# Cross-attention and feed-forward block followed by RWKV-style time and channel mixing

A Trainium2 kernel in raw Bass, and a series of changes to it. Each change is traced through the code, then its result is given.

The kernel handles eight batches in a hardware loop of `OUTER` = 4 trips on every engine, with `UNROLL` = 2 batches interleaved stage by stage. Each of the two has its own copy of the working SBUF buffers and its own four PSUM banks, and some buffers are shared over time: `xin`, `zsum`, `dev` and `devsq` are parts of `v_rep`, and `kv` is `v_rep` itself. The sync engine loads inputs, spills and restacks the bf16 parts of Q and K, replicates the values and stores `yo`; the tensor, scalar, vector and gpsimd engines compute the stages between. Order comes from counting semaphores: `after` waits for the compute increments of a given batch, `landed` for all increments of its DMAs, and `Chain` makes an engine wait for its own previous result. The `Chain.end` assertion requires the number of links written to equal the number that the wait targets assume.

## The inputs

The reference program's inputs, by name, type and shape:

~~~text
x: float32 [8, 128, 256]
ctx_2048: float32 [8, 128, 256]
L0_xattn_Wq: float32 [128, 128]
L0_xattn_Wk: float32 [128, 128]
L0_xattn_Wv: float32 [128, 128]
L0_xattn_Wo: float32 [128, 128]
L0_xattn_ln_q_g: float32 [128]
L0_xattn_ln_q_b: float32 [128]
L0_xattn_ln_kv_g: float32 [128]
L0_xattn_ln_kv_b: float32 [128]
L0_xattn_ffn_ln_g: float32 [128]
L0_xattn_ffn_ln_b: float32 [128]
L0_xattn_W1: float32 [128, 256]
L0_xattn_b1: float32 [256]
L0_xattn_W2: float32 [256, 128]
L0_xattn_b2: float32 [128]
L1_xattn_ln1_w: float32 [256]
L1_xattn_ln1_b: float32 [256]
L1_xattn_ln2_w: float32 [256]
L1_xattn_ln2_b: float32 [256]
L1_xattn_maa_x: float32 [256]
L1_xattn_maa_w1: float32 [256, 160]
L1_xattn_maa_w2: float32 [5, 32, 256]
L1_xattn_maa_stack: float32 [5, 256]
L1_xattn_time_decay: float32 [256]
L1_xattn_decay_w1: float32 [256, 64]
L1_xattn_decay_w2: float32 [64, 256]
L1_xattn_faaaa: float32 [32, 8]
L1_xattn_Wr: float32 [256, 256]
L1_xattn_Wk: float32 [256, 256]
L1_xattn_Wv: float32 [256, 256]
L1_xattn_Wg: float32 [256, 256]
L1_xattn_Wo: float32 [256, 256]
L1_xattn_gn_w: float32 [256]
L1_xattn_gn_b: float32 [256]
L1_xattn_ffn_maa_k: float32 [256]
L1_xattn_ffn_maa_r: float32 [256]
L1_xattn_ffn_Wk: float32 [256, 256]
L1_xattn_ffn_Wr: float32 [256, 256]
L1_xattn_ffn_Wv: float32 [256, 256]
~~~

## The kernel

This version passes the check below.

~~~python
from contextlib import ExitStack
import math
import numpy as np
import concourse.bass as bass
from concourse import mybir
F32 = mybir.dt.float32
BF16 = mybir.dt.bfloat16
ALU = mybir.AluOpType
ACT = mybir.ActivationFunctionType
AX = mybir.AxisListType
B, C, T = 8, 128, 256
H0, D0 = 16, 8
NT = C
E = T
H1, S1 = 32, 8
NM = 32
ND = 64
EPS = 1e-5
UNROLL = 2
SCORE_SCALE = 1.0 / math.sqrt(D0)
Q_PARTS = (0, 0, 1, 1, 0, 2)
K_PARTS = (0, 1, 0, 1, 2, 0)
SCORE_ROWS = len(Q_PARTS) * D0
GUARD_ROWS = SCORE_ROWS + 2
MIX_K, MIX_W, MIX_V, MIX_R, MIX_G = range(5)
VEC_NAMES = ["ln_q_g", "ln_q_b", "ln_kv_g", "ln_kv_b", "ffn_g", "ffn_b", "b1_0", "b1_1", "b2"]
VEC_NAMES += [f"{n}_{h}" for n in ("ln1_w", "ln1_b", "ln2_w", "ln2_b", "maa_x", "stack0", "stack1", "stack2", "stack3",
                                   "stack4", "decay", "faaaa", "gn_w", "gn_b", "ffn_k", "ffn_r") for h in range(2)]
VEC = {n: j for j, n in enumerate(VEC_NAMES)}
NVEC = len(VEC_NAMES)
WEIGHTS = [("center", C), ("ident", C), ("Wq", C), ("Wk", C), ("Wv", C), ("W1", 2 * C), ("W2", 2 * C),
           ("maa_w1", 2 * 160), ("maa_w2", E), ("decay_w1", 2 * ND),
           ("WrT", 2 * E), ("WkT", 2 * E), ("WvT", 2 * E), ("WgT", 2 * E), ("WoT", 2 * E),
           ("FkT", 2 * E), ("FrT", 2 * E), ("FvT", 2 * E), ("heads", 16), ("mean", 1), ("Wo", 2 * C),
           ("maa_w2_last", E), ("decay_w2", E)]
WCOL = {}
_at = 0
for _n, _w in WEIGHTS:
    WCOL[_n] = (_at, _w)
    _at += _w
NW = _at
def build(nc, x, ctx_in, weights, vecs, pos, vones, first, out):
    with ExitStack() as stack:
        def sb(name, shape, dt=F32):
            return stack.enter_context(nc.sbuf_tensor(name, shape, dt))
        def sem(name):
            return stack.enter_context(nc.semaphore(name))
        U = range(UNROLL)
        W = sb("W", [128, NW])
        vec = sb("vec", [128, NVEC])
        pe_tab = sb("pe_tab", [128, T])
        ident_bf = sb("ident_bf", [128, 128], BF16)
        stacks = nc.dram_tensor("stacks", (UNROLL, 2, H0, SCORE_ROWS, T), BF16, kind="Internal").ap()
        values = nc.dram_tensor("values", (UNROLL, 2, 128, NT), F32, kind="Internal").ap()
        def w(name, a=0, n=None):
            c, width = WCOL[name]
            return W[:, c + a:c + a + (n if n is not None else width - a)]
        def v(name):
            return vec[:, VEC[name]:VEC[name] + 1]
        def per(name, shape, dt=F32):
            return [sb(f"{name}{u}", shape, dt) for u in U]
        v_rep = per("v_rep", [128, 2, S1, NT])
        xin, zsum, dev, devsq = [[v_rep[u][:, a, 4 * b:4 * b + 4, :].rearrange("p (s q) t -> p s (q t)", s=2) for u in U]
                                 for a in range(2) for b in range(2)]
        var0 = per("var0", [128, 4])
        rstd0 = per("rstd0", [128, 4])
        nrm = devsq
        qn = per("qn", [128, T])
        kvn = per("kvn", [128, T])
        parts = per("parts", [128, 3, 2, T], BF16)
        left = zsum
        q_stack = per("q_stack", [128, H0 // 2, T], BF16)
        k_stack = per("k_stack", [128, H0 // 2, T], BF16)
        v_pad = per("v_pad", [128, 2, H0, 128])
        top = per("top", [128, 2, H0])
        guard = per("guard", [128, 2, 2, H0], BF16)
        guard_t = per("guard_t", [2 * H0, T], BF16)
        rden = per("rden", [64, 2, T])
        ctxn = per("ctxn", [64, 2, T])
        res = per("res", [128, T])
        fdev = per("fdev", [128, T])
        fdevsq = per("fdevsq", [128, T])
        fvar = per("fvar", [128, 2])
        frstd = per("frstd", [128, 2])
        fn1 = per("fn1", [128, T])
        fn = per("fn", [128, T])
        hid = per("hid", [128, 2, T])
        x1 = per("x1", [128, E])
        prev = per("prev", [128, 2, 2])
        s0 = per("s0", [128, 2, S1])
        stats = per("stats", [128, 2])
        mv = per("mv", [128, 1])
        rs1 = per("rs1", [128, 1])
        xh = per("xh", [128, E])
        xd = per("xd", [128, E])
        xt = per("xt", [128, 2, NT + 1])
        sx = per("sx", [128, 2, NT])
        xx = per("xx", [128, 2, NT])
        th = per("th", [128, 2, NT])
        mix = per("mix", [128, 5, 2, NT])
        mixed = mix
        rk = per("rk", [128, 2, 2, NT])
        vt = per("vt", [128, 2, NT])
        dec1 = per("dec1", [ND, NT])
        dec2 = per("dec2", [128, 2, NT])
        dec = per("dec", [128, 2, NT])
        kv = v_rep
        st = per("st", [128, 2, S1, NT])
        probs = [[st[u][:, j, 0:4, :].rearrange("p (a b) t -> p a (b t)", a=2) for j in range(2)] for u in U]
        rst = st
        ruk = per("ruk", [128, 2, NT])
        csum = per("csum", [128, H1])
        att = per("att", [128, E])
        att2 = per("att2", [128, E])
        attsq = per("attsq", [128, E])
        hsum = per("hsum", [128, H1])
        hvar = per("hvar", [128, H1])
        hrs = per("hrs", [128, H1])
        gate = per("gate", [128, 2, NT])
        gate2 = per("gate2", [128, 2, NT])
        ag = per("ag", [128, 2, NT])
        ag2 = per("ag2", [128, 2, NT])
        x2 = per("x2", [128, E])
        kk = per("kk", [128, 2, NT])
        kk2 = per("kk2", [128, 2, NT])
        rr = per("rr", [128, E])
        rr2 = per("rr2", [128, E])
        y = xd
        yo = per("yo", [128, E])
        epsc = sb("epsc", [128, 1])
        mhalf = sb("mhalf", [128, H1])
        bank = [[stack.enter_context(nc.psum_tensor(f"bank{u}_{j}", [128, 512], F32)) for j in range(4)] for u in U]
        s_const = sem("s_const")
        s_setup = sem("s_setup")
        names = ("zsum centred devs var vareps rstd spread qkvn q_k v_done parts v_padded scored top "
                 "guard guard_T guard_c scoreT probs_ready pv ctxn wo res fcentred fdevs fvar fvareps frstd fspread "
                 "fn ffn1 gelu ffn2 x1 mv1 rstd1 xh1 xh1_T xx1 maa1 tanh1 maa2 mixed rkv rk_sb v_sb gd dec1 dec2 dec2_p dec "
                 "kv st rst_low rst_high ruk att hsum1 hvareps hrs attn attn_T gexp ag wo1 x2 mv2 rstd2 xh2 xh2_T xkr "
                 "ffk ffr rexp kk ffv done").split()
        S = {n: sem("s_" + n) for n in names}
        S.update({(n, u): sem(f"s_{n}{u}") for n in ("x_in", "prev_in", "stacked", "guard_in", "v_rep", "spilled", "v_out", "out_done") for u in U})
        def landed(eng, name, i, u, dmas=1):
            eng.wait_ge(S[name, u], i * (16 * dmas) + 16 * dmas)
        def after(eng, name, i, u, per_batch=1, upto=None):
            n = per_batch if upto is None else upto
            eng.wait_ge(S[name], i * (UNROLL * per_batch) + u * per_batch + n)
        block = stack.enter_context(nc.Block())
        OUTER = B // UNROLL
        class Chain:
            def __init__(self, eng, name, i, each):
                self.eng, self.i, self.each, self.n = eng, i, each, 0
                self.sem = chain_sems[name]
            def link(self, ins):
                self.n += 1
                ins.then_inc(self.sem, 1)
                self.eng.wait_ge(self.sem, self.i * self.each + self.n)
            def end(self):
                assert self.n == self.each, (self.n, self.each)
        chain_sems = {n: sem("s_chain_" + n) for n in ("dve", "act", "pool")}
        @block.sync
        def _(sp):
            sp.dma_start(W[:, :], weights).then_inc(s_const, 16)
            sp.dma_start(vec[:, :], vecs).then_inc(s_const, 16)
            sp.dma_start(pe_tab[:, :], pos).then_inc(s_const, 16)
            for u in U:
                sp.dma_start(v_pad[u][:, :, :, :], vones).then_inc(s_const, 16)
            with sp.Fori(0, OUTER) as i:
                for u in U:
                    b = i * UNROLL + u
                    sp.wait_ge(S["done"], i * UNROLL)
                    xb = x[bass.ds(b, 1), :, :].rearrange("a c t -> (a c) t")
                    cb = ctx_in[bass.ds(b, 1), :, :].rearrange("a c t -> (a c) t")
                    sp.dma_start(xin[u][:, 0, :], xb).then_inc(S["x_in", u], 16)
                    sp.dma_start(xin[u][:, 1, :], cb).then_inc(S["x_in", u], 16)
                    sp.dma_start(prev[u][:, :, :].rearrange("p h r -> p (h r)"),
                                 first[bass.ds(b, 1), :, 0:4].rearrange("a p n -> (a p) n")).then_inc(S["prev_in", u], 16)
                    sp.dma_start(s0[u][:, :, :].rearrange("p h d -> p (h d)"),
                                 first[bass.ds(b, 1), :, 4:20].rearrange("a p n -> (a p) n")).then_inc(S["prev_in", u], 16)
                for u in U:
                    if u == 0:
                        sp.wait_ge(s_setup, 3 + UNROLL)
                    after(sp, "parts", i, u)
                    for side, which in enumerate((Q_PARTS, K_PARTS)):
                        for r, part in enumerate(which):
                            sp.dma_start(stacks[u, side].rearrange("h (r d) t -> r h d t", d=D0)[r], parts[u][:, part, side, :]
                                         ).then_inc(S["spilled", u], 16)
                for u in U:
                    landed(sp, "spilled", i, u, 12)
                    for side, dst in enumerate((q_stack, k_stack)):
                        for e in range(2):
                            sp.dma_start(dst[u][64 * e:64 * e + SCORE_ROWS, :, :],
                                         stacks[u, side].rearrange("(g e) r t -> e r g t", e=2)[e]).then_inc(S["stacked", u], 16)
                for u in U:
                    after(sp, "guard_c", i, u)
                    for part in range(2):
                        for e in range(2):
                            row = 64 * e + SCORE_ROWS + part
                            sp.dma_start(q_stack[u][row:row + 1, :, :], guard_t[u][part * H0 + e:part * H0 + H0:2, :]
                                         ).then_inc(S["guard_in", u], 16)
                for u in U:
                    after(sp, "v_sb", i, u)
                    sp.dma_start(values[u].rearrange("h p t -> p h t"), vt[u][:, :, :]).then_inc(S["v_out", u], 16)
                for u in U:
                    landed(sp, "v_out", i, u)
                    for h in range(2):
                        sp.dma_start(v_rep[u][:, h, :, :], values[u, h].rearrange("(g d) t -> g (d t)", d=S1)[:, None, :]
                                     .broadcast_to([16, S1, S1 * NT])).then_inc(S["v_rep", u], 16)
                for u in U:
                    b = i * UNROLL + u
                    after(sp, "done", i, u)
                    sp.dma_start(out[bass.ds(b, 1), :, :].rearrange("a l e -> (a l) e"), yo[u][:, :]).then_inc(S["out_done", u], 16)
            for u in U:
                sp.wait_ge(S["out_done", u], 16 * OUTER)
        @block.tensor
        def _(pe):
            pe.wait_ge(s_const, 16 * (3 + UNROLL))
            pe.wait_ge(s_setup, 3 + UNROLL)
            ident = w("ident")
            with pe.Fori(0, OUTER) as i:
                def each(stage):
                    for u in U:
                        stage(u, bank[u])
                def centre(u, bk):
                    after(pe, "zsum", i, u)
                    pe.matmul(bk[0][:, :], w("center"), zsum[u][:, :, :].rearrange("p a t -> p (a t)"), start=True, stop=True).then_inc(S["centred"], 1)
                each(centre)
                def variance(u, bk):
                    after(pe, "devs", i, u, 2)
                    for j in range(4):
                        mm = pe.matmul(bk[1][:, j:j + 1], devsq[u][:, j // 2, (j % 2) * 128:(j % 2) * 128 + 128],
                                       w("mean"), start=True, stop=True)
                    mm.then_inc(S["var"], 1)
                each(variance)
                def spread(u, bk):
                    after(pe, "rstd", i, u)
                    for j in range(4):
                        mm = pe.matmul(bk[2][:, j * 128:(j + 1) * 128], rstd0[u][:, j:j + 1].broadcast_to([128, 128]), ident,
                                       start=True, stop=True)
                    mm.then_inc(S["spread"], 1)
                each(spread)
                def project(u, bk):
                    after(pe, "qkvn", i, u)
                    pe.matmul(bk[0][:, 0:T], w("Wq"), qn[u][:, :], start=True, stop=True)
                    pe.matmul(bk[0][:, T:2 * T], w("Wk"), kvn[u][:, :], start=True, stop=True).then_inc(S["q_k"], 1)
                    for j in range(2):
                        mm = pe.matmul(bk[1][:, j * 128:(j + 1) * 128], kvn[u][:, j * 128:(j + 1) * 128], w("Wv"),
                                       start=True, stop=True)
                    mm.then_inc(S["v_done"], 1)
                each(project)
                def scores(u, bk, h):
                    if h == 0:
                        landed(pe, "stacked", i, u, 4)
                    if h >= 2:
                        after(pe, "top", i, u, H0, h - 1)
                    e = 64 * (h % 2)
                    for j in range(2):
                        mm = pe.matmul(bk[2 + h % 2][:, j * T:(j + 1) * T],
                                       q_stack[u][e:e + SCORE_ROWS, h // 2, j * 128:(j + 1) * 128],
                                       k_stack[u][e:e + SCORE_ROWS, h // 2, :], start=True, stop=True)
                    mm.then_inc(S["scored"], 1)
                for u in U:
                    for h in range(H0):
                        scores(u, bank[u], h)
                def guard_turn(u, bk):
                    after(pe, "guard", i, u)
                    for j in range(2):
                        mm = pe.matmul(bk[0][0:2 * H0, j * 128:(j + 1) * 128], guard[u][:, j, :, :].rearrange("p a h -> p (a h)"),
                                       ident_bf[:, :], start=True, stop=True)
                    mm.then_inc(S["guard_T"], 1)
                each(guard_turn)
                def scores_t(u, bk, h):
                    if h == 0:
                        landed(pe, "guard_in", i, u, 4)
                        after(pe, "top", i, u, H0)
                    if h >= 2:
                        after(pe, "probs_ready", i, u, H0, h - 1)
                    e = 64 * (h % 2)
                    for j in range(2):
                        mm = pe.matmul(bk[2 + h % 2][:, j * T:(j + 1) * T],
                                       k_stack[u][e:e + GUARD_ROWS, h // 2, j * 128:(j + 1) * 128],
                                       q_stack[u][e:e + GUARD_ROWS, h // 2, :], start=True, stop=True)
                    mm.then_inc(S["scoreT"], 1)
                def weigh(u, bk, h):
                    if h == 0:
                        after(pe, "v_padded", i, u)
                    after(pe, "probs_ready", i, u, H0, h + 1)
                    half = h // 8
                    for j in range(2):
                        mm = pe.matmul(bk[1][:, half * T:(half + 1) * T], v_pad[u][:, j, h, :], probs[u][h % 2][:, j, :],
                                       start=(h % 8 == 0 and j == 0), stop=(h % 8 == 7 and j == 1))
                    mm.then_inc(S["pv"], 1)
                for u in U:
                    for h in range(H0 + 1):
                        if h < H0:
                            scores_t(u, bank[u], h)
                        if h > 0:
                            weigh(u, bank[u], h - 1)
                def wo(u, bk):
                    after(pe, "ctxn", i, u)
                    for half in range(2):
                        mm = pe.matmul(bk[0][:, 0:T], w("Wo", half * C, C)[0:64, :], ctxn[u][:, half, :], start=half == 0, stop=half == 1)
                    mm.then_inc(S["wo"], 1)
                each(wo)
                def fcentre(u, bk):
                    after(pe, "res", i, u)
                    pe.matmul(bk[2][:, 0:T], w("center"), res[u][:, :], start=True, stop=True).then_inc(S["fcentred"], 1)
                each(fcentre)
                def fvariance(u, bk):
                    after(pe, "fdevs", i, u, 2)
                    for j in range(2):
                        mm = pe.matmul(bk[3][:, j:j + 1], fdevsq[u][:, j * 128:(j + 1) * 128], w("mean"), start=True, stop=True)
                    mm.then_inc(S["fvar"], 1)
                each(fvariance)
                def fspread(u, bk):
                    after(pe, "frstd", i, u)
                    for j in range(2):
                        mm = pe.matmul(bk[2][:, j * 128:(j + 1) * 128], frstd[u][:, j:j + 1].broadcast_to([128, 128]), ident,
                                       start=True, stop=True)
                    mm.then_inc(S["fspread"], 1)
                each(fspread)
                def ffn1(u, bk):
                    after(pe, "fn", i, u)
                    for m in range(2):
                        mm = pe.matmul(bk[0][:, m * T:(m + 1) * T], w("W1", m * 128, 128), fn[u][:, :], start=True, stop=True)
                    mm.then_inc(S["ffn1"], 1)
                each(ffn1)
                def ffn2(u, bk):
                    after(pe, "gelu", i, u)
                    for m in range(2):
                        mm = pe.matmul(bk[1][:, 0:T], w("W2", m * 128, 128), hid[u][:, m, :], start=m == 0, stop=m == 1)
                    mm.then_inc(S["ffn2"], 1)
                each(ffn2)
                def turn1(u, bk):
                    after(pe, "xh1", i, u)
                    for h in range(2):
                        mm = pe.transpose(bk[2][:, h * 128:(h + 1) * 128], xh[u][:, h * 128:(h + 1) * 128], ident)
                    mm.then_inc(S["xh1_T"], 1)
                each(turn1)
                def maa1(u, bk):
                    after(pe, "xx1", i, u)
                    for m, n in ((0, 128), (1, 32)):
                        for h in range(2):
                            mm = pe.matmul(bk[3][0:n, m * 128:(m + 1) * 128], w("maa_w1", h * 160 + m * 128, n), xx[u][:, h, :],
                                           start=h == 0, stop=h == 1)
                    mm.then_inc(S["maa1"], 1)
                each(maa1)
                def maa2(u, bk):
                    after(pe, "tanh1", i, u, 2)
                    for g in range(5):
                        for h in range(2):
                            p0 = 32 * g if g < 4 else 0
                            wt = w("maa_w2" if g < 4 else "maa_w2_last", h * 128, 128)[p0:p0 + 32, :]
                            col = (g // 4) * 256 + h * 128
                            mm = pe.matmul(bk[g % 4][:, col:col + 128], wt, th[u][p0:p0 + 32, g // 4, :], start=True, stop=True)
                    mm.then_inc(S["maa2"], 1)
                each(maa2)
                def channelwise(dst, name, src):
                    for m in range(2):
                        for h in range(2):
                            mm = pe.matmul(dst[:, m * 128:(m + 1) * 128], w(name, h * E + m * 128, 128), src[:, h, :],
                                           start=h == 0, stop=h == 1)
                    return mm
                def tokenwise(dst, name, src):
                    for h in range(2):
                        mm = pe.matmul(dst, src[:, h, :], w(name, h * E, E), start=h == 0, stop=h == 1)
                    return mm
                def rkv(u, bk):
                    after(pe, "mixed", i, u)
                    channelwise(bk[0][:, 0:E], "WvT", mixed[u][:, MIX_V]).then_inc(S["rkv"], 1)
                    channelwise(bk[3][:, 0:E], "WrT", mixed[u][:, MIX_R])
                    channelwise(bk[3][:, E:2 * E], "WkT", mixed[u][:, MIX_K]).then_inc(S["rkv"], 1)
                    for h in range(2):
                        mm = pe.matmul(bk[2][0:ND, 0:NT], w("decay_w1", h * ND, ND), mixed[u][:, MIX_W, h, :], start=h == 0, stop=h == 1)
                    mm.then_inc(S["gd"], 1)
                    channelwise(bk[1][:, 0:E], "WgT", mixed[u][:, MIX_G]).then_inc(S["gd"], 1)
                each(rkv)
                def decay(u, bk):
                    after(pe, "dec1", i, u)
                    for m in range(2):
                        mm = pe.matmul(bk[2][:, 256 + m * 128:256 + (m + 1) * 128], w("decay_w2", m * 128, 128)[0:ND, :], dec1[u][:, :],
                                       start=True, stop=True)
                    mm.then_inc(S["dec2_p"], 1)
                    after(pe, "v_sb", i, u)
                    tokenwise(bk[0][:, 0:E], "WvT", mixed[u][:, MIX_V]).then_inc(S["dec2_p"], 1)
                each(decay)
                def attend(u, bk):
                    after(pe, "ruk", i, u)
                    for h in range(2):
                        pe.matmul(bk[3][:, 256 + h * 16:256 + h * 16 + 16], ruk[u][:, h, :], w("heads"), start=True, stop=True)
                    after(pe, "rst_low", i, u)
                    after(pe, "rst_high", i, u)
                    for h in range(2):
                        for d in range(S1):
                            mm = pe.matmul(bk[3][:, (h * S1 + d) * 16:(h * S1 + d + 1) * 16], rst[u][:, h, d, :], w("heads"),
                                           start=True, stop=True)
                    mm.then_inc(S["att"], 1)
                each(attend)
                def turn_att(u, bk):
                    after(pe, "attn", i, u)
                    for h in range(2):
                        mm = pe.transpose(bk[2][:, h * 128:(h + 1) * 128], att[u][:, h * 128:(h + 1) * 128], ident)
                    mm.then_inc(S["attn_T"], 1)
                each(turn_att)
                def wo1(u, bk):
                    after(pe, "ag", i, u)
                    tokenwise(bk[0][:, 0:E], "WoT", ag2[u]).then_inc(S["wo1"], 1)
                each(wo1)
                def turn2(u, bk):
                    after(pe, "xh2", i, u)
                    for h in range(2):
                        mm = pe.transpose(bk[2][:, h * 128:(h + 1) * 128], xh[u][:, h * 128:(h + 1) * 128], ident)
                    mm.then_inc(S["xh2_T"], 1)
                each(turn2)
                def ff_in(u, bk):
                    after(pe, "xkr", i, u)
                    channelwise(bk[3][:, 0:E], "FkT", mixed[u][:, 0]).then_inc(S["ffk"], 1)
                    tokenwise(bk[0][:, 0:E], "FrT", mixed[u][:, 1]).then_inc(S["ffr"], 1)
                each(ff_in)
                def ff_out(u, bk):
                    after(pe, "kk", i, u)
                    tokenwise(bk[1][:, 0:E], "FvT", kk2[u]).then_inc(S["ffv"], 1)
                each(ff_out)
        @block.scalar
        def _(act):
            act.wait_ge(s_const, 16 * (3 + UNROLL))
            with act.Fori(0, OUTER) as i:
                ch = Chain(act, "act", i, 5 * UNROLL)
                for u in U:
                    after(act, "centred", i, u)
                    act.activation(dev[u][:, :, :], bank[u][0][:, :], ACT.Copy).then_inc(S["devs"], 1)
                    act.activation(devsq[u][:, :, :], bank[u][0][:, :], ACT.Square).then_inc(S["devs"], 1)
                for u in U:
                    after(act, "v_done", i, u)
                    for j in range(2):
                        for s in range(2):
                            ins = act.activation(diag(v_pad[u], j, s), bank[u][1][:, j * 128 + s * 64:j * 128 + s * 64 + 64]
                                                 .rearrange("p (g d) -> p g d", d=D0), ACT.Copy)
                    ins.then_inc(S["v_padded"], 1)
                for u in U:
                    after(act, "guard_T", i, u)
                    act.activation(guard_t[u][:, :], bank[u][0][0:2 * H0, 0:T], ACT.Copy).then_inc(S["guard_c"], 1)
                for u in U:
                    for h in range(H0):
                        after(act, "scoreT", i, u, H0, h + 1)
                        if h >= 2:
                            after(act, "pv", i, u, H0, h - 1)
                        act.activation(probs[u][h % 2][:, :, :], bank[u][2 + h % 2][:, :], ACT.Exp,
                                       scale=SCORE_SCALE).then_inc(S["probs_ready"], 1)
                for u in U:
                    after(act, "fcentred", i, u)
                    act.activation(fdev[u][:, :], bank[u][2][:, 0:T], ACT.Copy).then_inc(S["fdevs"], 1)
                    act.activation(fdevsq[u][:, :], bank[u][2][:, 0:T], ACT.Square).then_inc(S["fdevs"], 1)
                for u in U:
                    after(act, "ffn1", i, u)
                    for m in range(2):
                        ins = act.activation(hid[u][:, m, :], bank[u][0][:, m * T:(m + 1) * T], ACT.Gelu, bias=v(f"b1_{m}"))
                    ins.then_inc(S["gelu"], 1)
                for u in U:
                    after(act, "maa1", i, u)
                    act.activation(th[u][:, 0, :], bank[u][3][:, 0:128], ACT.Tanh).then_inc(S["tanh1"], 1)
                    act.activation(th[u][0:32, 1, :], bank[u][3][0:32, 128:256], ACT.Tanh).then_inc(S["tanh1"], 1)
                for u in U:
                    after(act, "rkv", i, u, 2, 1)
                    act.activation(vt[u][:, :, :], bank[u][0][:, 0:E], ACT.Copy).then_inc(S["v_sb"], 1)
                    after(act, "rkv", i, u, 2)
                    act.activation(rk[u][:, :, :, :], bank[u][3][:, :], ACT.Copy).then_inc(S["rk_sb"], 1)
                    after(act, "gd", i, u, 2, 1)
                    act.activation(dec1[u][:, :], bank[u][2][0:ND, 0:NT], ACT.Tanh).then_inc(S["dec1"], 1)
                for u in U:
                    after(act, "dec2_p", i, u, 2, 1)
                    for m in range(2):
                        ch.link(act.activation(dec2[u][:, m, :], bank[u][2][:, 256 + m * 128:256 + (m + 1) * 128], ACT.Exp, bias=v(f"decay_{m}")))
                    act.activation(dec[u][:, :, :], dec2[u][:, :, :], ACT.Exp, scale=-1.0).then_inc(S["dec"], 1)
                    after(act, "gd", i, u, 2)
                    ch.link(act.activation(gate2[u][:, :, :], bank[u][1][:, 0:E], ACT.Copy))
                    act.activation(gate[u][:, :, :], bank[u][1][:, 0:E], ACT.Exp, scale=-1.0).then_inc(S["gexp"], 1)
                for u in U:
                    after(act, "ffk", i, u)
                    ch.link(act.activation(kk[u][:, :, :], bank[u][3][:, 0:E], ACT.Relu))
                    act.activation(kk2[u][:, :, :], kk[u][:, :, :], ACT.Square).then_inc(S["kk"], 1)
                    after(act, "ffr", i, u)
                    ch.link(act.activation(rr[u][:, :], bank[u][0][:, 0:E], ACT.Exp, scale=-1.0))
                    act.activation(rr2[u][:, :], rr[u][:, :], ACT.Copy, bias=1.0).then_inc(S["rexp"], 1)
                ch.end()
        @block.gpsimd
        def _(pool):
            pool.memset(mhalf[:, :], -0.5).then_inc(s_setup, 1)
            pool.memset(epsc[:, :], EPS).then_inc(s_setup, 1)
            for u in U:
                pool.memset(k_stack[u][:, :, :], 1.0).then_inc(s_setup, 1)
            pool.wait_ge(s_const, 16 * (3 + UNROLL))
            pool.tensor_copy(ident_bf[:, :], w("ident")).then_inc(s_setup, 1)
            pool.wait_ge(s_setup, 3 + UNROLL)
            with pool.Fori(0, OUTER) as i:
                for u in U:
                    landed(pool, "x_in", i, u, 2)
                    pool.tensor_tensor(zsum[u][:, :, :], xin[u][:, :, :], pe_tab[:, None, :].broadcast_to([128, 2, T]), ALU.add).then_inc(S["zsum"], 1)
                for u in U:
                    after(pool, "vareps", i, u)
                    pool.tensor_tensor(rstd0[u][:, :], var0[u][:, :], mhalf[:, 0:4], ALU.pow).then_inc(S["rstd"], 1)
                for u in U:
                    after(pool, "fvareps", i, u)
                    pool.tensor_tensor(frstd[u][:, :], fvar[u][:, :], mhalf[:, 0:2], ALU.pow).then_inc(S["frstd"], 1)
                for u in U:
                    after(pool, "mv1", i, u)
                    pool.tensor_tensor(rs1[u][:, :], mv[u][:, :], mhalf[:, 0:1], ALU.pow).then_inc(S["rstd1"], 1)
                for u in U:
                    landed(pool, "v_rep", i, u, 2)
                    after(pool, "rk_sb", i, u)
                    for h in range(2):
                        ins = pool.tensor_tensor(kv[u][:, h, :, :], v_rep[u][:, h, :, :], rk[u][:, 1, h, None, :].broadcast_to([128, S1, NT]), ALU.mult)
                    ins.then_inc(S["kv"], 1)
                for u in U:
                    after(pool, "st", i, u, 2, 1)
                    pool.tensor_tensor(rst[u][:, 0, :, :], st[u][:, 0, :, :], rk[u][:, 0, 0, None, :].broadcast_to([128, S1, NT]), ALU.mult).then_inc(S["rst_low"], 1)
                for u in U:
                    after(pool, "hvareps", i, u)
                    pool.tensor_tensor(hrs[u][:, :], hvar[u][:, :], mhalf[:, :], ALU.pow).then_inc(S["hrs"], 1)
                for u in U:
                    after(pool, "mv2", i, u)
                    pool.tensor_tensor(rs1[u][:, :], mv[u][:, :], mhalf[:, 0:1], ALU.pow).then_inc(S["rstd2"], 1)
        @block.vector
        def _(dve):
            dve.wait_ge(s_const, 16 * (3 + UNROLL))
            with dve.Fori(0, OUTER) as i:
                ch = Chain(dve, "dve", i, DVE_LINKS * UNROLL)
                for u in U:
                    after(dve, "var", i, u)
                    dve.tensor_scalar(var0[u][:, :], bank[u][1][:, 0:4], EPS, None, ALU.add).then_inc(S["vareps"], 1)
                for u in U:
                    after(dve, "spread", i, u)
                    ch.link(dve.tensor_tensor(nrm[u][:, :, :], bank[u][2][:, :].rearrange("p (a t) -> p a t", a=2), dev[u][:, :, :], ALU.mult))
                    dve.tensor_scalar(qn[u][:, :], nrm[u][:, 0, :], v("ln_q_g"), v("ln_q_b"), ALU.mult, ALU.add)
                    dve.tensor_scalar(kvn[u][:, :], nrm[u][:, 1, :], v("ln_kv_g"), v("ln_kv_b"), ALU.mult, ALU.add).then_inc(S["qkvn"], 1)
                for u in U:
                    after(dve, "q_k", i, u)
                    flat = lambda a: a.rearrange("p s t -> p (s t)")
                    ch.link(dve.tensor_copy(flat(parts[u][:, 0]), bank[u][0][:, :]))
                    ch.link(dve.tensor_tensor(flat(left[u][:, :, :]), bank[u][0][:, :], flat(parts[u][:, 0]), ALU.subtract))
                    ch.link(dve.tensor_copy(flat(parts[u][:, 1]), flat(left[u][:, :, :])))
                    dve.tensor_tensor(flat(parts[u][:, 2]), flat(left[u][:, :, :]), flat(parts[u][:, 1]), ALU.subtract).then_inc(S["parts"], 1)
                for u in U:
                    for h in range(H0):
                        after(dve, "scored", i, u, H0, h + 1)
                        dve.tensor_reduce(top[u][:, :, h], bank[u][2 + h % 2][:, :].rearrange("p (a t) -> p a t", a=2), AX.X, ALU.max
                                          ).then_inc(S["top"], 1)
                    after(dve, "top", i, u, H0)
                    ch.link(dve.tensor_scalar(guard[u][:, :, 0, :], top[u][:, :, :], -1.0, None, ALU.mult))
                    dve.scalar_tensor_tensor(out=guard[u][:, :, 1, :], in0=top[u][:, :, :], scalar=-1.0, in1=guard[u][:, :, 0, :],
                                             op0=ALU.mult, op1=ALU.subtract).then_inc(S["guard"], 1)
                for u in U:
                    after(dve, "pv", i, u, H0)
                    flat = lambda a: a.rearrange("p s t -> p (s t)")
                    ch.link(dve.reciprocal(flat(rden[u][:, :, :]), bank[u][1][64:128, :]))
                    dve.tensor_tensor(flat(ctxn[u][:, :, :]), bank[u][1][0:64, :], flat(rden[u][:, :, :]), ALU.mult).then_inc(S["ctxn"], 1)
                for u in U:
                    after(dve, "wo", i, u)
                    dve.tensor_tensor(res[u][:, :], bank[u][0][:, 0:T], qn[u][:, :], ALU.add).then_inc(S["res"], 1)
                for u in U:
                    after(dve, "fvar", i, u)
                    dve.tensor_scalar(fvar[u][:, :], bank[u][3][:, 0:2], EPS, None, ALU.add).then_inc(S["fvareps"], 1)
                for u in U:
                    after(dve, "fspread", i, u)
                    ch.link(dve.tensor_tensor(fn1[u][:, :], bank[u][2][:, 0:T], fdev[u][:, :], ALU.mult))
                    dve.tensor_scalar(fn[u][:, :], fn1[u][:, :], v("ffn_g"), v("ffn_b"), ALU.mult, ALU.add).then_inc(S["fn"], 1)
                def token_norm(u, src, mv_name):
                    ch.link(dve.tensor_reduce(stats[u][:, 0:1], src[u][:, :], AX.X, ALU.add))
                    ch.link(dve.scalar_tensor_tensor(out=xd[u][:, :], in0=stats[u][:, 0:1].broadcast_to([128, E]), scalar=-1.0 / E, in1=src[u][:, :],
                                                     op0=ALU.mult, op1=ALU.add))
                    ch.link(dve.tensor_tensor(att[u][:, :], xd[u][:, :], xd[u][:, :], ALU.mult))
                    ch.link(dve.tensor_reduce(stats[u][:, 1:2], att[u][:, :], AX.X, ALU.add))
                    dve.tensor_scalar(mv[u][:, :], stats[u][:, 1:2], 1.0 / E, EPS, ALU.mult, ALU.add).then_inc(S[mv_name], 1)
                def shift(u, g, b_, row):
                    src = bank[u][2]
                    dve.tensor_copy(xt[u][:, :, 0], prev[u][:, :, row])
                    for h in range(2):
                        ins = dve.tensor_scalar(xt[u][:, h, 1:NT + 1], src[:, h * 128:(h + 1) * 128], v(f"{g}_{h}"), v(f"{b_}_{h}"), ALU.mult, ALU.add)
                    ch.link(ins)
                    ch.link(dve.tensor_tensor(sx[u][:, :, :], xt[u][:, :, 0:NT], xt[u][:, :, 1:NT + 1], ALU.subtract))
                for u in U:
                    after(dve, "ffn2", i, u)
                    ch.link(dve.scalar_tensor_tensor(out=x1[u][:, :], in0=bank[u][1][:, 0:T], scalar=v("b2"), in1=res[u][:, :],
                                                     op0=ALU.add, op1=ALU.add))
                    token_norm(u, x1, "mv1")
                for u in U:
                    after(dve, "rstd1", i, u)
                    dve.tensor_scalar(xh[u][:, :], xd[u][:, :], rs1[u][:, :], None, ALU.mult).then_inc(S["xh1"], 1)
                for u in U:
                    after(dve, "xh1_T", i, u)
                    landed(dve, "prev_in", i, u, 2)
                    shift(u, "ln1_w", "ln1_b", 1)
                    for h in range(2):
                        ins = dve.scalar_tensor_tensor(out=xx[u][:, h, :], in0=sx[u][:, h, :], scalar=v(f"maa_x_{h}"), in1=xt[u][:, h, 1:NT + 1],
                                                       op0=ALU.mult, op1=ALU.add)
                    ins.then_inc(S["xx1"], 1)
                for u in U:
                    after(dve, "maa2", i, u)
                    for g in range(5):
                        for h in range(2):
                            col = (g // 4) * 256 + h * 128
                            ins = dve.scalar_tensor_tensor(out=mix[u][:, g, h, :], in0=bank[u][g % 4][:, col:col + 128], scalar=v(f"stack{g}_{h}"),
                                                           in1=sx[u][:, h, :], op0=ALU.add, op1=ALU.mult)
                    ch.link(ins)
                    for h in range(2):
                        ins = dve.tensor_tensor(mixed[u][:, :, h, :], mix[u][:, :, h, :], xt[u][:, h, None, 1:NT + 1].broadcast_to([128, 5, NT]), ALU.add)
                    ins.then_inc(S["mixed"], 1)
                for u in U:
                    after(dve, "rk_sb", i, u)
                    for h in range(2):
                        ins = dve.scalar_tensor_tensor(out=ruk[u][:, h, :], in0=rk[u][:, 0, h, :], scalar=v(f"faaaa_{h}"), in1=rk[u][:, 1, h, :],
                                                       op0=ALU.mult, op1=ALU.mult)
                    ins.then_inc(S["ruk"], 1)
                for u in U:
                    after(dve, "kv", i, u)
                    after(dve, "dec", i, u)
                    for h in range(2):
                        dve.tensor_copy(st[u][:, h, :, 0], s0[u][:, h, :])
                        for d in range(S1):
                            ins = dve.tensor_tensor_scan(st[u][:, h, d, 1:NT], dec[u][:, h, 0:NT - 1], kv[u][:, h, d, 0:NT - 1],
                                                         s0[u][:, h, d:d + 1], ALU.mult, ALU.add)
                        ins.then_inc(S["st"], 1)
                    after(dve, "st", i, u, 2)
                    dve.tensor_tensor(rst[u][:, 1, :, :], st[u][:, 1, :, :], rk[u][:, 0, 1, None, :].broadcast_to([128, S1, NT]), ALU.mult).then_inc(S["rst_high"], 1)
                for u in U:
                    after(dve, "att", i, u)
                    ch.link(dve.tensor_copy(csum[u][:, :], bank[u][3][:, 256:256 + H1]))
                    hd = lambda a: a[:, :].rearrange("p (h d) -> p h d", d=S1)
                    bc = lambda a: a[:, :, None].broadcast_to([128, H1, S1])
                    after(dve, "dec2_p", i, u, 2)
                    ch.link(dve.tensor_tensor(hd(att2[u]), bank[u][0][:, 0:E].rearrange("p (h d) -> p h d", d=S1), bc(csum[u]), ALU.mult))
                    for h in range(2):
                        ins = dve.tensor_tensor(att[u][:, h * 128:(h + 1) * 128].rearrange("p (g d) -> p g d", d=S1),
                                                bank[u][3][:, h * 128:(h + 1) * 128].rearrange("p (d g) -> p g d", g=16),
                                                att2[u][:, h * 128:(h + 1) * 128].rearrange("p (g d) -> p g d", d=S1), ALU.add)
                    ch.link(ins)
                    ch.link(dve.tensor_reduce(hsum[u][:, :], hd(att[u]), AX.X, ALU.add))
                    ch.link(dve.scalar_tensor_tensor(out=hd(att2[u]), in0=bc(hsum[u]), scalar=-1.0 / S1, in1=hd(att[u]), op0=ALU.mult, op1=ALU.add))
                    ch.link(dve.tensor_tensor(attsq[u][:, :], att2[u][:, :], att2[u][:, :], ALU.mult))
                    ch.link(dve.tensor_reduce(hvar[u][:, :], hd(attsq[u]), AX.X, ALU.add))
                    dve.tensor_scalar(hvar[u][:, :], hvar[u][:, :], 1.0 / S1, EPS, ALU.mult, ALU.add).then_inc(S["hvareps"], 1)
                for u in U:
                    hd = lambda a: a[:, :].rearrange("p (h d) -> p h d", d=S1)
                    after(dve, "hrs", i, u)
                    dve.tensor_tensor(hd(att[u]), hd(att2[u]), hrs[u][:, :, None].broadcast_to([128, H1, S1]), ALU.mult).then_inc(S["attn"], 1)
                for u in U:
                    after(dve, "gexp", i, u)
                    ch.link(dve.tensor_scalar(gate[u][:, :, :], gate[u][:, :, :], 1.0, None, ALU.add))
                    ch.link(dve.reciprocal(gate[u][:, :, :], gate[u][:, :, :]))
                    ch.link(dve.tensor_tensor(gate2[u][:, :, :], gate2[u][:, :, :], gate[u][:, :, :], ALU.mult))
                    after(dve, "attn_T", i, u)
                    for h in range(2):
                        ins = dve.tensor_scalar(ag[u][:, h, :], bank[u][2][:, h * 128:(h + 1) * 128], v(f"gn_w_{h}"), v(f"gn_b_{h}"), ALU.mult, ALU.add)
                    ch.link(ins)
                    dve.tensor_tensor(ag2[u][:, :, :], ag[u][:, :, :], gate2[u][:, :, :], ALU.mult).then_inc(S["ag"], 1)
                for u in U:
                    after(dve, "wo1", i, u)
                    ch.link(dve.tensor_tensor(x2[u][:, :], bank[u][0][:, 0:E], x1[u][:, :], ALU.add))
                    token_norm(u, x2, "mv2")
                for u in U:
                    after(dve, "rstd2", i, u)
                    dve.tensor_scalar(xh[u][:, :], xd[u][:, :], rs1[u][:, :], None, ALU.mult).then_inc(S["xh2"], 1)
                for u in U:
                    after(dve, "xh2_T", i, u)
                    shift(u, "ln2_w", "ln2_b", 0)
                    for m, name in enumerate(("ffn_k", "ffn_r")):
                        for h in range(2):
                            ins = dve.scalar_tensor_tensor(out=mixed[u][:, m, h, :], in0=sx[u][:, h, :], scalar=v(f"{name}_{h}"),
                                                           in1=xt[u][:, h, 1:NT + 1], op0=ALU.mult, op1=ALU.add)
                    ins.then_inc(S["xkr"], 1)
                for u in U:
                    after(dve, "rexp", i, u)
                    ch.link(dve.reciprocal(rr[u][:, :], rr2[u][:, :]))
                    after(dve, "ffv", i, u)
                    ch.link(dve.tensor_tensor(y[u][:, :], bank[u][1][:, 0:E], rr[u][:, :], ALU.mult))
                    dve.wait_ge(S["out_done", u], i * 16)
                    dve.tensor_tensor(yo[u][:, :], y[u][:, :], x2[u][:, :], ALU.add).then_inc(S["done"], 1)
                ch.end()
DVE_LINKS = 35
def diag(v_pad, j, s):
    ap = v_pad[:, j, s * 8:(s + 1) * 8, 0:D0]
    dims = [list(d) for d in ap.ap]
    dims[1][0] += D0
    return bass.AP(tensor=ap.tensor, offset=ap.offset, ap=dims)
def kernel(**inputs):
    import concourse.bacc as bacc
    from concourse.bass_utils import run_bass_kernel_spmd as run
    f = {k: np.asarray(a) for k, a in inputs.items()}
    L0 = {k[len("L0_xattn_"):]: a for k, a in f.items() if k.startswith("L0_")}
    L1 = {k[len("L1_xattn_"):]: a for k, a in f.items() if k.startswith("L1_")}
    def tiles(a, k=128):
        n = a.shape[0] // k
        return np.ascontiguousarray(a.reshape(n, k, -1).transpose(1, 0, 2)).reshape(k, -1)
    W = np.zeros((128, NW), np.float32)
    def put(name, a):
        c, width = WCOL[name]
        assert a.shape[1] == width, (name, a.shape, width)
        W[:a.shape[0], c:c + width] = a
    eye = np.eye(128, dtype=np.float32)
    put("center", eye - np.float32(1.0 / C))
    put("ident", eye)
    put("mean", np.full((128, 1), 1.0 / C, np.float32))
    put("heads", (np.arange(128)[:, None] // S1 == np.arange(16)[None, :]).astype(np.float32))
    for n in ("Wq", "Wk", "Wv"):
        put(n, L0[n])
    put("W1", L0["W1"])
    put("W2", tiles(L0["W2"]))
    put("Wo", tiles(L0["Wo"], 64))
    put("maa_w1", tiles(L1["maa_w1"]))
    put("maa_w2", L1["maa_w2"][:4].reshape(128, E))
    put("maa_w2_last", L1["maa_w2"][4])
    put("decay_w1", tiles(L1["decay_w1"]))
    put("decay_w2", L1["decay_w2"])
    for n in ("Wr", "Wk", "Wv", "Wg", "Wo"):
        put(n + "T", tiles(L1[n].T))
    for n, m in (("Fk", "ffn_Wk"), ("Fr", "ffn_Wr"), ("Fv", "ffn_Wv")):
        put(n + "T", tiles(L1[m].T))
    V = np.zeros((128, NVEC), np.float32)
    cols = {"ln_q_g": L0["ln_q_g"], "ln_q_b": L0["ln_q_b"], "ln_kv_g": L0["ln_kv_g"], "ln_kv_b": L0["ln_kv_b"],
            "ffn_g": L0["ffn_ln_g"], "ffn_b": L0["ffn_ln_b"], "b1": L0["b1"], "b2": L0["b2"]}
    two = {"ln1_w": "ln1_w", "ln1_b": "ln1_b", "ln2_w": "ln2_w", "ln2_b": "ln2_b", "maa_x": "maa_x", "decay": "time_decay",
           "faaaa": "faaaa", "gn_w": "gn_w", "gn_b": "gn_b", "ffn_k": "ffn_maa_k", "ffn_r": "ffn_maa_r"}
    cols.update({n: L1[m].reshape(-1) for n, m in two.items()})
    cols.update({f"stack{g}": L1["maa_stack"][g] for g in range(5)})
    for n, a in cols.items():
        if a.size == 128:
            V[:, VEC[n]] = a
        else:
            for h in range(2):
                V[:, VEC[f"{n}_{h}"]] = a[h * 128:(h + 1) * 128]
    ang = np.arange(T, dtype=np.float32)[:, None] * np.exp(np.arange(0, C, 2, dtype=np.float32) * np.float32(-math.log(10000.0) / C))
    pos = np.zeros((T, C), np.float32)
    pos[:, 0::2], pos[:, 1::2] = np.sin(ang), np.cos(ang)
    pos = np.ascontiguousarray(pos.T)
    vones = np.zeros((128, 2, H0, 128), np.float32)
    for h in range(H0):
        vones[:, :, h, 64 + (h % 8) * 8:64 + (h % 8) * 8 + 8] = 1.0
    before = f["ctx_2048"][:, 0:2].reshape(B, 2, 2, 128).transpose(0, 3, 2, 1).reshape(B, 128, 4)
    state = f["ctx_2048"][:, 2:2 + S1].reshape(B, 2, 128, S1).transpose(0, 2, 1, 3).reshape(B, 128, 2 * S1)
    first = np.ascontiguousarray(np.concatenate([before, state], axis=2))
    nc = bacc.Bacc("TRN2", target_bir_lowering=False, num_devices=1)
    arrays = {"in_x": np.ascontiguousarray(f["x"]), "in_ctx": np.ascontiguousarray(f["ctx_2048"]), "in_weights": W, "in_vecs": V,
              "in_pos": pos, "in_vones": vones, "in_first": first}
    aps = [nc.dram_tensor(n, a.shape, mybir.dt.from_np(a.dtype), kind="ExternalInput").ap() for n, a in arrays.items()]
    out = nc.dram_tensor("out", (B, NT, E), F32, kind="ExternalOutput").ap()
    build(nc, *aps, out)
    r = run(nc, [arrays], core_ids=[0])
    return r.results[0]["out"]
~~~

## The check

Each version is built for the chip and then run in the instruction-level simulator with its race detector on. The run must end, and the outputs must be finite and agree with the reference within bounds. A version can fail by a data race (a PSUM bank conflict among them), a semaphore race, a deadlock, NaN or inf, wrong values, a read of memory that it has not written, or a refusal by the build. The simulator fills memory that was never written with NaN and refuses most reads of bytes that still belong to an earlier tile.

## Change 1, to the kernel above

~~~diff
--- before.py
+++ after.py
@@ -584,7 +584,7 @@
                     token_norm(u, x1, "mv1")
                 for u in U:
                     after(dve, "rstd1", i, u)
-                    dve.tensor_scalar(xh[u][:, :], xd[u][:, :], rs1[u][:, :], None, ALU.mult).then_inc(S["xh1"], 1)
+                    dve.tensor_scalar(xh[u][:, :], x1[u][:, :], mv[u][:, 0:1], rs1[u][:, :], ALU.subtract, ALU.mult).then_inc(S["xh1"], 1)
                 for u in U:
                     after(dve, "xh1_T", i, u)
                     landed(dve, "prev_in", i, u, 2)
~~~

The change computes the first `xh` by subtracting `mv[u][:, 0:1]` from `x1` and multiplying by `rs1`, in place of scaling `xd` by `rs1`. Two things are to be checked: whether `x1` is complete and unmodified when `xh` is computed from it, and whether `mv[u][:, 0:1]` holds the row mean of `x1` at that read.

`x1[u]` is written by one `scalar_tensor_tensor` inside `ch.link`, so the vector engine waits for it before `token_norm(u, x1, "mv1")` starts. `token_norm` only reads it, in the first `tensor_reduce` and in the centring that writes `xd`. The changed line stands behind `after(dve, "rstd1", i, u)`, later on the same engine. At that read `x1` is complete and unmodified.

`mv` is allocated as `[128, 1]`, so `mv[u][:, 0:1]` is its only column. In `token_norm` the row sum goes to `stats[u][:, 0:1]` and the sum of squared deviations to `stats[u][:, 1:2]`. The last line writes `mv` from `stats[u][:, 1:2]`, times `1.0 / E`, plus `EPS`. The column is therefore the variance plus `EPS`, and gpsimd raises that same column to -0.5 to form `rs1`.

For a row of mean m and variance s the new line gives (x1 - s - EPS) * rs1 where (x1 - m) * rs1 is needed. Every element of the row is off by (m - s - EPS) * rs1. This `xh` is transposed, shifted and mixed into all five time-mix inputs, so the output values are wrong.

Verdict: it gives wrong values.

Result: the version gave wrong values.

~~~text
output 0 (8, 128, 256): relative error 3.148e-01 (under 2e-2 is asked for); farthest at (2, 104, 197): 1.5805507898330688 for 15.744288444519043
~~~

## Change 2, to the kernel above

~~~diff
--- before.py
+++ after.py
@@ -167,7 +167,7 @@
             with sp.Fori(0, OUTER) as i:
                 for u in U:
                     b = i * UNROLL + u
-                    sp.wait_ge(S["done"], i * UNROLL)
+                    sp.wait_ge(S["done"], i * UNROLL + UNROLL)
                     xb = x[bass.ds(b, 1), :, :].rearrange("a c t -> (a c) t")
                     cb = ctx_in[bass.ds(b, 1), :, :].rearrange("a c t -> (a c) t")
                     sp.dma_start(xin[u][:, 0, :], xb).then_inc(S["x_in", u], 16)
@@ -178,7 +178,7 @@
                                  first[bass.ds(b, 1), :, 4:20].rearrange("a p n -> (a p) n")).then_inc(S["prev_in", u], 16)
                 for u in U:
                     if u == 0:
-                        sp.wait_ge(s_setup, 3 + UNROLL)
+                        sp.wait_ge(s_setup, 2 + UNROLL)
                     after(sp, "parts", i, u)
                     for side, which in enumerate((Q_PARTS, K_PARTS)):
                         for r, part in enumerate(which):
@@ -207,14 +207,14 @@
                                      .broadcast_to([16, S1, S1 * NT])).then_inc(S["v_rep", u], 16)
                 for u in U:
                     b = i * UNROLL + u
-                    after(sp, "done", i, u)
+                    sp.wait_ge(S["done"], i * UNROLL + UNROLL + u + 1)
                     sp.dma_start(out[bass.ds(b, 1), :, :].rearrange("a l e -> (a l) e"), yo[u][:, :]).then_inc(S["out_done", u], 16)
             for u in U:
-                sp.wait_ge(S["out_done", u], 16 * OUTER)
+                sp.wait_ge(S["out_done", u], 16 * OUTER + 16)
         @block.tensor
         def _(pe):
             pe.wait_ge(s_const, 16 * (3 + UNROLL))
-            pe.wait_ge(s_setup, 3 + UNROLL)
+            pe.wait_ge(s_setup, 2 + UNROLL)
             ident = w("ident")
             with pe.Fori(0, OUTER) as i:
                 def each(stage):
@@ -485,12 +485,14 @@
         @block.gpsimd
         def _(pool):
             pool.memset(mhalf[:, :], -0.5).then_inc(s_setup, 1)
-            pool.memset(epsc[:, :], EPS).then_inc(s_setup, 1)
+            for u in U:
+                pool.memset(yo[u][:, 0:1], 0.0).then_inc(S["out_done", u], 16)
+                pool.memset(x2[u][:, 0:1], 0.0).then_inc(S["done"], 1)
             for u in U:
                 pool.memset(k_stack[u][:, :, :], 1.0).then_inc(s_setup, 1)
             pool.wait_ge(s_const, 16 * (3 + UNROLL))
             pool.tensor_copy(ident_bf[:, :], w("ident")).then_inc(s_setup, 1)
-            pool.wait_ge(s_setup, 3 + UNROLL)
+            pool.wait_ge(s_setup, 2 + UNROLL)
             with pool.Fori(0, OUTER) as i:
                 for u in U:
                     landed(pool, "x_in", i, u, 2)
@@ -672,7 +674,7 @@
                     ch.link(dve.reciprocal(rr[u][:, :], rr2[u][:, :]))
                     after(dve, "ffv", i, u)
                     ch.link(dve.tensor_tensor(y[u][:, :], bank[u][1][:, 0:E], rr[u][:, :], ALU.mult))
-                    dve.wait_ge(S["out_done", u], i * 16)
+                    dve.wait_ge(S["out_done", u], i * 16 + 16)
                     dve.tensor_tensor(yo[u][:, :], y[u][:, :], x2[u][:, :], ALU.add).then_inc(S["done"], 1)
                 ch.end()
 DVE_LINKS = 35
~~~

The change replaces the `epsc` memset with memsets of `yo` and `x2` that pre-increment `out_done` and `done`, and adjusts the waits on `done`, `out_done` and `s_setup`. Two things are to be checked: whether every wait on `done` and `out_done` counts the initial increments, and whether the increments of `s_setup` total the `2 + UNROLL` now waited for.

The new gpsimd loop runs for two values of `u`, so it adds 2 to `done` and 16 to each `out_done`. The vector engine adds 1 to `done` per batch, so `done` stands at 2 + 2i once all earlier trips are finished, which is the `i * UNROLL + UNROLL` of the input loads. The output DMA waits for 2 + 2i + u + 1, a count that needs this batch's own `yo` add.

Each `out_done` reaches 16 + 16i when the earlier output DMAs have landed, and the `yo` add waits for `i * 16 + 16`. After four trips it reaches 80, the `16 * OUTER + 16` of the final wait. The setup zeros in `yo` and `x2` precede the real writes: the first through `out_done` at 16, the second through `done` at 2 ahead of the first loads.

`s_setup` receives 1 from the `mhalf` memset, 2 from the `k_stack` memsets and 1 from the `ident_bf` copy, 4 in all. The waits in sync, tensor and gpsimd ask for `2 + UNROLL`, which is 4. The copy itself waits only for `s_const`, so the count is always reached.

Verdict: it passes the check.

Result: the version passed the check.

## Change 3, to the kernel above

~~~diff
--- before.py
+++ after.py
@@ -88,11 +88,10 @@
         x1 = per("x1", [128, E])
         prev = per("prev", [128, 2, 2])
         s0 = per("s0", [128, 2, S1])
-        stats = per("stats", [128, 2])
-        mv = per("mv", [128, 1])
+        stats = per("stats", [128, 6])
+        mv = per("mv", [128, 2])
         rs1 = per("rs1", [128, 1])
         xh = per("xh", [128, E])
-        xd = per("xd", [128, E])
         xt = per("xt", [128, 2, NT + 1])
         sx = per("sx", [128, 2, NT])
         xx = per("xx", [128, 2, NT])
@@ -125,7 +124,7 @@
         kk2 = per("kk2", [128, 2, NT])
         rr = per("rr", [128, E])
         rr2 = per("rr2", [128, E])
-        y = xd
+        y = per("y", [128, E])
         yo = per("yo", [128, E])
         epsc = sb("epsc", [128, 1])
         mhalf = sb("mhalf", [128, H1])
@@ -136,9 +135,9 @@
                  "guard guard_T guard_c scoreT probs_ready pv ctxn wo res fcentred fdevs fvar fvareps frstd fspread "
                  "fn ffn1 gelu ffn2 x1 mv1 rstd1 xh1 xh1_T xx1 maa1 tanh1 maa2 mixed rkv rk_sb v_sb gd dec1 dec2 dec2_p dec "
                  "kv st rst_low rst_high ruk att hsum1 hvareps hrs attn attn_T gexp ag wo1 x2 mv2 rstd2 xh2 xh2_T xkr "
-                 "ffk ffr rexp kk ffv done").split()
+                 "ffk ffr rexp kk ffv done out_done").split()
         S = {n: sem("s_" + n) for n in names}
-        S.update({(n, u): sem(f"s_{n}{u}") for n in ("x_in", "prev_in", "stacked", "guard_in", "v_rep", "spilled", "v_out", "out_done") for u in U})
+        S.update({(n, u): sem(f"s_{n}{u}") for n in ("x_in", "prev_in", "stacked", "guard_in", "v_rep", "spilled", "v_out") for u in U})
         def landed(eng, name, i, u, dmas=1):
             eng.wait_ge(S[name, u], i * (16 * dmas) + 16 * dmas)
         def after(eng, name, i, u, per_batch=1, upto=None):
@@ -208,9 +207,8 @@
                 for u in U:
                     b = i * UNROLL + u
                     after(sp, "done", i, u)
-                    sp.dma_start(out[bass.ds(b, 1), :, :].rearrange("a l e -> (a l) e"), yo[u][:, :]).then_inc(S["out_done", u], 16)
-            for u in U:
-                sp.wait_ge(S["out_done", u], 16 * OUTER)
+                    sp.dma_start(out[bass.ds(b, 1), :, :].rearrange("a l e -> (a l) e"), yo[u][:, :]).then_inc(S["out_done"], 16)
+                sp.wait_ge(S["out_done"], (i + 1) * (16 * UNROLL))
         @block.tensor
         def _(pe):
             pe.wait_ge(s_const, 16 * (3 + UNROLL))
@@ -503,7 +501,7 @@
                     pool.tensor_tensor(frstd[u][:, :], fvar[u][:, :], mhalf[:, 0:2], ALU.pow).then_inc(S["frstd"], 1)
                 for u in U:
                     after(pool, "mv1", i, u)
-                    pool.tensor_tensor(rs1[u][:, :], mv[u][:, :], mhalf[:, 0:1], ALU.pow).then_inc(S["rstd1"], 1)
+                    pool.tensor_tensor(rs1[u][:, :], mv[u][:, 1:2], mhalf[:, 0:1], ALU.pow).then_inc(S["rstd1"], 1)
                 for u in U:
                     landed(pool, "v_rep", i, u, 2)
                     after(pool, "rk_sb", i, u)
@@ -518,7 +516,7 @@
                     pool.tensor_tensor(hrs[u][:, :], hvar[u][:, :], mhalf[:, :], ALU.pow).then_inc(S["hrs"], 1)
                 for u in U:
                     after(pool, "mv2", i, u)
-                    pool.tensor_tensor(rs1[u][:, :], mv[u][:, :], mhalf[:, 0:1], ALU.pow).then_inc(S["rstd2"], 1)
+                    pool.tensor_tensor(rs1[u][:, :], mv[u][:, 1:2], mhalf[:, 0:1], ALU.pow).then_inc(S["rstd2"], 1)
         @block.vector
         def _(dve):
             dve.wait_ge(s_const, 16 * (3 + UNROLL))
@@ -564,12 +562,9 @@
                     ch.link(dve.tensor_tensor(fn1[u][:, :], bank[u][2][:, 0:T], fdev[u][:, :], ALU.mult))
                     dve.tensor_scalar(fn[u][:, :], fn1[u][:, :], v("ffn_g"), v("ffn_b"), ALU.mult, ALU.add).then_inc(S["fn"], 1)
                 def token_norm(u, src, mv_name):
-                    ch.link(dve.tensor_reduce(stats[u][:, 0:1], src[u][:, :], AX.X, ALU.add))
-                    ch.link(dve.scalar_tensor_tensor(out=xd[u][:, :], in0=stats[u][:, 0:1].broadcast_to([128, E]), scalar=-1.0 / E, in1=src[u][:, :],
-                                                     op0=ALU.mult, op1=ALU.add))
-                    ch.link(dve.tensor_tensor(att[u][:, :], xd[u][:, :], xd[u][:, :], ALU.mult))
-                    ch.link(dve.tensor_reduce(stats[u][:, 1:2], att[u][:, :], AX.X, ALU.add))
-                    dve.tensor_scalar(mv[u][:, :], stats[u][:, 1:2], 1.0 / E, EPS, ALU.mult, ALU.add).then_inc(S[mv_name], 1)
+                    ch.link(dve.bn_stats(stats[u][:, :], src[u][:, :]))
+                    ch.link(dve.bn_aggr(mv[u][:, :], stats[u][:, :]))
+                    dve.tensor_scalar(mv[u][:, 1:2], mv[u][:, 1:2], EPS, None, ALU.add).then_inc(S[mv_name], 1)
                 def shift(u, g, b_, row):
                     src = bank[u][2]
                     dve.tensor_copy(xt[u][:, :, 0], prev[u][:, :, row])
@@ -584,7 +579,7 @@
                     token_norm(u, x1, "mv1")
                 for u in U:
                     after(dve, "rstd1", i, u)
-                    dve.tensor_scalar(xh[u][:, :], xd[u][:, :], rs1[u][:, :], None, ALU.mult).then_inc(S["xh1"], 1)
+                    dve.tensor_scalar(xh[u][:, :], x1[u][:, :], mv[u][:, 0:1], rs1[u][:, :], ALU.subtract, ALU.mult).then_inc(S["xh1"], 1)
                 for u in U:
                     after(dve, "xh1_T", i, u)
                     landed(dve, "prev_in", i, u, 2)
@@ -658,7 +653,7 @@
                     token_norm(u, x2, "mv2")
                 for u in U:
                     after(dve, "rstd2", i, u)
-                    dve.tensor_scalar(xh[u][:, :], xd[u][:, :], rs1[u][:, :], None, ALU.mult).then_inc(S["xh2"], 1)
+                    dve.tensor_scalar(xh[u][:, :], x2[u][:, :], mv[u][:, 0:1], rs1[u][:, :], ALU.subtract, ALU.mult).then_inc(S["xh2"], 1)
                 for u in U:
                     after(dve, "xh2_T", i, u)
                     shift(u, "ln2_w", "ln2_b", 0)
@@ -672,10 +667,11 @@
                     ch.link(dve.reciprocal(rr[u][:, :], rr2[u][:, :]))
                     after(dve, "ffv", i, u)
                     ch.link(dve.tensor_tensor(y[u][:, :], bank[u][1][:, 0:E], rr[u][:, :], ALU.mult))
-                    dve.wait_ge(S["out_done", u], i * 16)
+                    if u == 0:
+                        pass
                     dve.tensor_tensor(yo[u][:, :], y[u][:, :], x2[u][:, :], ALU.add).then_inc(S["done"], 1)
                 ch.end()
-DVE_LINKS = 35
+DVE_LINKS = 31
 def diag(v_pad, j, s):
     ap = v_pad[:, j, s * 8:(s + 1) * 8, 0:D0]
     dims = [list(d) for d in ap.ap]
~~~

The change computes `token_norm` with `bn_stats` and `bn_aggr`, gives `y` its own buffer, and makes `out_done` one semaphore, waited on by `sp` each iteration. Two things are to be checked: whether each `yo` write follows the previous output DMA's completion without a direct wait on `out_done`, and whether `mv` holds mean and variance plus `EPS` where read, with links totalling `DVE_LINKS`.

Each trip issues two output DMAs of 16 on `out_done`, and the trip ends with `sp.wait_ge(S["out_done"], (i + 1) * (16 * UNROLL))`. That count is every increment issued so far, so it is met only when both transfers have landed. The next trip's `x_in` loads are issued after it. gpsimd's `zsum` waits for those loads, `centred`, `devs` and `var` follow, and the vector engine passes `after(dve, "var", i, u)` long before its `yo` add. The write thus follows the completed read, and the last trip's wait covers the final outputs.

`bn_aggr` fills `mv`, now `[128, 2]`, with the mean in column 0 and the variance in column 1, behind a link. The in-place add touches column 1 only and increments `mv1` or `mv2`, which releases gpsimd's `rs1` from `mv[u][:, 1:2]`. `xh` reads column 0 after `rstd1` or `rstd2`. The second `token_norm` comes after `xh1_T`, hence after the first `xh` was finished.

`token_norm` drops from four links to two and is called twice per batch. 35 - 4 = 31 is the new `DVE_LINKS`.

Verdict: it passes the check.

Result: the version passed the check.

## Change 4, on top of change 2

~~~diff
--- before.py
+++ after.py
@@ -127,7 +127,6 @@
         rr2 = per("rr2", [128, E])
         y = xd
         yo = per("yo", [128, E])
-        epsc = sb("epsc", [128, 1])
         mhalf = sb("mhalf", [128, H1])
         bank = [[stack.enter_context(nc.psum_tensor(f"bank{u}_{j}", [128, 512], F32)) for j in range(4)] for u in U]
         s_const = sem("s_const")
@@ -674,7 +673,7 @@
                     ch.link(dve.reciprocal(rr[u][:, :], rr2[u][:, :]))
                     after(dve, "ffv", i, u)
                     ch.link(dve.tensor_tensor(y[u][:, :], bank[u][1][:, 0:E], rr[u][:, :], ALU.mult))
-                    dve.wait_ge(S["out_done", u], i * 16 + 16)
+                    dve.wait_ge(S["out_done", u], i * 16)
                     dve.tensor_tensor(yo[u][:, :], y[u][:, :], x2[u][:, :], ALU.add).then_inc(S["done"], 1)
                 ch.end()
 DVE_LINKS = 35
~~~

The change deletes the `epsc` buffer and lowers the vector engine's wait on `out_done` before the `yo` write from `i * 16 + 16` to `i * 16`. Two things are to be checked: whether no instruction still refers to `epsc`, and whether `out_done` at `i * 16` guarantees that the previous output DMA has finished reading `yo`.

In the version it starts from, `epsc` is named only in `epsc = sb("epsc", [128, 1])`; its memset is gone and the norms add the constant `EPS`. Deleting the line leaves nothing unresolved.

`out_done` starts at 16 from the `yo` memset and gains 16 per output DMA, so the full count before the write of trip i is 16 + 16i. A wait for `i * 16` is met with the previous DMA outstanding. The sync queue supplies the order. It issues that DMA and then the next `x_in` loads, each of 128 rows and so spread over all 16 engines. The Trainium skill, in "DMA: Bandwidth & Descriptors", states that when a later descriptor on one queue of one engine completes, an earlier one has finished reading.

`landed(pool, "x_in", i, u, 2)` takes the full 32 * (i + 1), so all 16 engines have read `yo` out before `zsum`, and the `yo` write descends from `zsum`. In trip 0 the loads wait for `done` at 2, which the `x2` memsets supply, and each Pool core finishes its share of the `yo` memset before the `x2` memset behind it.

Verdict: it passes the check.

Result: the version passed the check.

## Change 5, on top of change 3

~~~diff
--- before.py
+++ after.py
@@ -592,8 +592,8 @@
                     after(dve, "maa2", i, u)
                     for g in range(5):
                         for h in range(2):
-                            col = (g // 4) * 256 + h * 128
-                            ins = dve.scalar_tensor_tensor(out=mix[u][:, g, h, :], in0=bank[u][g % 4][:, col:col + 128], scalar=v(f"stack{g}_{h}"),
+                            col = (g % 2) * 256 + h * 128
+                            ins = dve.scalar_tensor_tensor(out=mix[u][:, g, h, :], in0=bank[u][g // 2][:, col:col + 128], scalar=v(f"stack{g}_{h}"),
                                                            in1=sx[u][:, h, :], op0=ALU.add, op1=ALU.mult)
                     ch.link(ins)
                     for h in range(2):
~~~

The change makes the vector engine's `mix` computation read group `g` from bank `g // 2` at column `(g % 2) * 256 + h * 128`. Two things are to be checked: whether `maa2` writes each group at the bank and columns now read, and whether all reads of those banks finish before `rkv` overwrites them.

`maa2` writes group `g` to `bk[g % 4]` at `col = (g // 4) * 256 + h * 128`. Groups 0 to 3 therefore lie in columns 0:256 of banks 0 to 3, and group 4 in columns 256:512 of bank 0. The changed read takes group 0 from bank 0, columns 0:256, which agrees.

For `g` = 1 it reads bank 0, columns 256:512, which hold group 4. For `g` = 2 it reads bank 1, columns 0:256, which hold group 1. For `g` = 3 it reads bank 1, columns 256:512, last written by `weigh` with `half` = 1, the attention sums of heads 8 to 15. For `g` = 4 it reads bank 2, columns 0:256, which hold group 2.

The order is intact: `rkv` waits for `mixed`, which the vector engine increments after the `ch.link(ins)` that closes these reads. All the columns read were written, so the values are finite, but `MIX_W`, `MIX_V` and `MIX_G` each get another group's data, and `MIX_R` gets an earlier stage's. They feed the decay, value, receptance and gate projections, so the output is wrong.

Verdict: it gives wrong values.

Result: the version gave wrong values.

~~~text
output 0 (8, 128, 256): relative error 2.916e-01 (under 2e-2 is asked for); farthest at (7, 98, 154): 22.3195858001709 for 7.201905727386475
~~~

## Change 6, on top of change 2

~~~diff
--- before.py
+++ after.py
@@ -127,7 +127,6 @@
         rr2 = per("rr2", [128, E])
         y = xd
         yo = per("yo", [128, E])
-        epsc = sb("epsc", [128, 1])
         mhalf = sb("mhalf", [128, H1])
         bank = [[stack.enter_context(nc.psum_tensor(f"bank{u}_{j}", [128, 512], F32)) for j in range(4)] for u in U]
         s_const = sem("s_const")
@@ -167,7 +166,7 @@
             with sp.Fori(0, OUTER) as i:
                 for u in U:
                     b = i * UNROLL + u
-                    sp.wait_ge(S["done"], i * UNROLL + UNROLL)
+                    sp.wait_ge(S["done"], i * UNROLL)
                     xb = x[bass.ds(b, 1), :, :].rearrange("a c t -> (a c) t")
                     cb = ctx_in[bass.ds(b, 1), :, :].rearrange("a c t -> (a c) t")
                     sp.dma_start(xin[u][:, 0, :], xb).then_inc(S["x_in", u], 16)
~~~

The change deletes the `epsc` buffer and lowers the wait on `done` before the input loads from `i * UNROLL + UNROLL` to `i * UNROLL`. Two things are to be checked: whether loads into `xin` still follow the previous iteration's last use of the `v_rep` memory it shares, and whether the setup memset of `x2` is ordered before the vector engine's first `x2` write.

Before trip i's loads, for i of 1 or more, sync has passed the previous trip's output loop. Its last wait there, `i * UNROLL + UNROLL + u + 1` taken at trip i - 1 and `u` = 1, is 2i + 2. That is the full count, 2 from the `x2` memsets plus 2i batches, and the lowered wait of 2i adds nothing to it. The loads come next in sync's program, behind both final `yo` adds. The last readers of `v_rep` are the scans over `kv`, and the vector engine waits for them with `after(dve, "st", i, u, 2)` before those adds, so `xin` overwrites nothing in use.

In trip 0 the wait is 0, and loads may run beside the gpsimd setup; they fill `xin`, `prev` and `s0`, while the memsets fill other buffers. The `x2` memsets stand ahead of `zsum` on gpsimd. The Trainium skill, in "GPSIMD Engine Reference", states that a core starts an instruction after finishing its share of the one before, and that completion needs all eight cores. The `zsum` increment therefore follows the `x2` memsets, and the vector engine's `x2` add descends from `zsum` through `centred` to `wo1`. `epsc` is no longer named anywhere.

Verdict: it passes the check.

Result: the version passed the check.
